# Reordering the per-turn schedule on ScalarE, TensorE and VectorE: attention product of batch b-2 moved behind the scores of batch b, with the m_ps and s_ps waits rearranged

A Trainium2 kernel in raw Bass, reviewed for correctness before it was run.

## The reference

~~~python
import numpy as np
import jax
import jax.numpy as jnp
def _softmax(x, axis=-1):
    return jax.nn.softmax(x, axis=axis)
def _gelu(x):
    return jax.nn.gelu(x, approximate=True)
def _silu(x):
    return jax.nn.silu(x)
def _sigmoid(x):
    return jax.nn.sigmoid(x)
def _layernorm(x, axis=-1, eps=1e-05):
    m = jnp.mean(x, axis=axis, keepdims=True)
    v = jnp.var(x, axis=axis, keepdims=True)
    return (x - m) / jnp.sqrt(v + eps)
def _scatter_add(tgt, idx, src, axis=0):
    return tgt.at[idx].add(src)
def _segment_sum(src, seg, n):
    return jax.ops.segment_sum(src, seg, n)
kernel_name = 'mk_xattn_ffn_d1_seqx_r4_373030'
def setup_inputs(seed: int=0):
    np.random.seed(seed)
    _w = jnp.asarray
    def _rec_inputs():
        import jax
        import jax.numpy as jnp
        _rk = jax.random.key(seed)
        x = -0.0002928 + 1 * jax.random.normal(jax.random.fold_in(_rk, 1), (16, 256, 256), jnp.float32)
        _lenS = 256 - jax.random.randint(jax.random.fold_in(_rk, 7), (16,), 0, max(1, 256 // 4) + 1, jnp.int32)
        _lenS2 = 77 - jax.random.randint(jax.random.fold_in(_rk, 8), (16,), 0, max(1, 77 // 4) + 1, jnp.int32)
        _ctx_1024P = jax.random.normal(jax.random.fold_in(_rk, 11), (16, 16, 256), jnp.float32)
        _ctx_1024c = jax.random.dirichlet(jax.random.fold_in(_rk, 511), 0.3 * jnp.ones((16,), jnp.float32), (16, 77))
        _ctx_1024t = jnp.einsum('bsk,bkd->bsd', _ctx_1024c, _ctx_1024P)
        _ctx_1024t = _ctx_1024t * jax.lax.rsqrt(jnp.mean(jnp.square(_ctx_1024t)) + 1e-12) * 0.953939
        ctx_1024 = -1.39393e-06 + 0.999914 * (_ctx_1024t + 0.3 * jax.random.normal(jax.random.fold_in(_rk, 611), (16, 77, 256), jnp.float32))
        return (x, ctx_1024)
    x, ctx_1024 = _rec_inputs()
    def _L0_xattn_setup():
        import jax, jax.numpy as jnp
        import numpy as np
        D_MODEL = 256
        N_HEADS = 16
        HEAD_DIM = D_MODEL // N_HEADS
        def sparsemax(x):
            x = x - jnp.max(x, axis=-1, keepdims=True)
            zs = -jnp.sort(-x, axis=-1)
            L = x.shape[-1]
            rho = jnp.arange(1, L + 1, dtype=x.dtype)
            cssv = jnp.cumsum(zs, axis=-1) - 1.0
            support = zs > cssv / rho
            k = jnp.maximum(jnp.sum(support, axis=-1, keepdims=True), 1)
            tau = jnp.take_along_axis(cssv, k - 1, axis=-1) / k.astype(x.dtype)
            return jnp.clip(x - tau, 0.0)
        def _split_heads(x):
            B, L, _ = x.shape
            return x.reshape(B, L, N_HEADS, HEAD_DIM).transpose(0, 2, 1, 3)
        key = jax.random.key(seed)
        ks = jax.random.split(key, 11)
        B, L = (2, 512)
        s = 0.02
        inp = {'q': jax.random.normal(ks[0], (B, L, D_MODEL), jnp.float32), 'k': jax.random.normal(ks[1], (B, L, D_MODEL), jnp.float32), 'v': jax.random.normal(ks[2], (B, L, D_MODEL), jnp.float32), 'Wq': jax.random.normal(ks[3], (D_MODEL, D_MODEL), jnp.float32) * s, 'bq': jnp.zeros((D_MODEL,), jnp.float32), 'Wk': jax.random.normal(ks[4], (D_MODEL, D_MODEL), jnp.float32) * s, 'bk': jnp.zeros((D_MODEL,), jnp.float32), 'Wv': jax.random.normal(ks[5], (D_MODEL, D_MODEL), jnp.float32) * s, 'bv': jnp.zeros((D_MODEL,), jnp.float32), 'Wo': jax.random.normal(ks[6], (D_MODEL, D_MODEL), jnp.float32) * s, 'bo': jnp.zeros((D_MODEL,), jnp.float32)}
        return inp
    _L0_xattn_all = _L0_xattn_setup()
    _L0_xattn_in = {k: v for k, v in _L0_xattn_all.items() if k in ('Wq', 'bq', 'Wk', 'bk', 'Wv', 'bv', 'Wo', 'bo')}
    del _L0_xattn_all
    def _L0_ffn_setup():
        import jax, jax.numpy as jnp
        import numpy as np
        E = 8
        K = 2
        D = 256
        H = 256
        B, T = (2, 256)
        key = jax.random.key(seed)
        ks = jax.random.split(key, 6)
        s = 0.02
        return {'x': jax.random.normal(ks[0], (B, T, D), dtype=jnp.float32), 'gate_w': jax.random.normal(ks[1], (E, D), dtype=jnp.float32) * s, 'lb_bias': jnp.zeros((E,), dtype=jnp.float32), 'w1': jax.random.normal(ks[2], (E, H, D), dtype=jnp.float32) * s, 'w2': jax.random.normal(ks[3], (E, D, H), dtype=jnp.float32) * s, 'cfc': jax.random.normal(ks[4], (H, D), dtype=jnp.float32) * s, 'cproj': jax.random.normal(ks[5], (D, H), dtype=jnp.float32) * s}
    _L0_ffn_all = _L0_ffn_setup()
    _L0_ffn_in = {k: v for k, v in _L0_ffn_all.items() if k in ('gate_w', 'lb_bias', 'w1', 'w2', 'cfc', 'cproj')}
    del _L0_ffn_all
    return {'x': x, 'ctx_1024': ctx_1024, 'L0_xattn_Wq': _L0_xattn_in['Wq'], 'L0_xattn_bq': _L0_xattn_in['bq'], 'L0_xattn_Wk': _L0_xattn_in['Wk'], 'L0_xattn_bk': _L0_xattn_in['bk'], 'L0_xattn_Wv': _L0_xattn_in['Wv'], 'L0_xattn_bv': _L0_xattn_in['bv'], 'L0_xattn_Wo': _L0_xattn_in['Wo'], 'L0_xattn_bo': _L0_xattn_in['bo'], 'L0_ffn_gate_w': _L0_ffn_in['gate_w'], 'L0_ffn_lb_bias': _L0_ffn_in['lb_bias'], 'L0_ffn_w1': _L0_ffn_in['w1'], 'L0_ffn_w2': _L0_ffn_in['w2'], 'L0_ffn_cfc': _L0_ffn_in['cfc'], 'L0_ffn_cproj': _L0_ffn_in['cproj']}
def reference(x, ctx_1024, L0_xattn_Wq, L0_xattn_bq, L0_xattn_Wk, L0_xattn_bk, L0_xattn_Wv, L0_xattn_bv, L0_xattn_Wo, L0_xattn_bo, L0_ffn_gate_w, L0_ffn_lb_bias, L0_ffn_w1, L0_ffn_w2, L0_ffn_cfc, L0_ffn_cproj):
    import jax
    import jax.numpy as jnp
    def _L0_xattn_ref(q, k, v, Wq, bq, Wk, bk, Wv, bv, Wo, bo):
        import jax, jax.numpy as jnp
        import numpy as np
        D_MODEL = 256
        N_HEADS = 16
        HEAD_DIM = D_MODEL // N_HEADS
        def sparsemax(x):
            x = x - jnp.max(x, axis=-1, keepdims=True)
            zs = -jnp.sort(-x, axis=-1)
            L = x.shape[-1]
            rho = jnp.arange(1, L + 1, dtype=x.dtype)
            cssv = jnp.cumsum(zs, axis=-1) - 1.0
            support = zs > cssv / rho
            k = jnp.maximum(jnp.sum(support, axis=-1, keepdims=True), 1)
            tau = jnp.take_along_axis(cssv, k - 1, axis=-1) / k.astype(x.dtype)
            return jnp.clip(x - tau, 0.0)
        def _split_heads(x):
            B, L, _ = x.shape
            return x.reshape(B, L, N_HEADS, HEAD_DIM).transpose(0, 2, 1, 3)
        qh = _split_heads(q @ Wq + bq)
        kh = _split_heads(k @ Wk + bk)
        vh = _split_heads(v @ Wv + bv)
        scale = HEAD_DIM ** (-0.5)
        scores = jnp.einsum('bhqd,bhkd->bhqk', qh, kh) * scale
        attn = sparsemax(scores)
        out = jnp.einsum('bhqk,bhkd->bhqd', attn, vh)
        B, L = (q.shape[0], q.shape[1])
        out = out.transpose(0, 2, 1, 3).reshape(B, L, D_MODEL)
        return out @ Wo + bo
    def _L0_ffn_ref(x, gate_w, lb_bias, w1, w2, cfc, cproj):
        import jax, jax.numpy as jnp
        import numpy as np
        E = 8
        K = 2
        D = 256
        H = 256
        B, T = (2, 256)
        Bx, Tx, Dx = x.shape
        logits = jnp.einsum('btd,ed->bte', x, gate_w)
        _, idx = jax.lax.top_k(logits + lb_bias, K)
        sel_logits = jnp.take_along_axis(logits, idx, axis=-1)
        w = jax.nn.sigmoid(sel_logits)
        w = w / (jnp.sum(w, axis=-1, keepdims=True) + 1e-06)
        xf = x.reshape(-1, Dx)
        idxf = idx.reshape(-1, K)
        wf = w.reshape(-1, K)
        onehot = jax.nn.one_hot(idxf, E, dtype=wf.dtype)
        we = jnp.einsum('nke,nk->ne', onehot, wf)
        hidden = jnp.square(jax.nn.relu(jnp.einsum('nd,ehd->neh', xf, w1)))
        expert_out = jnp.einsum('neh,edh->ned', hidden, w2)
        moe_out = jnp.einsum('ned,ne->nd', expert_out, we).reshape(Bx, Tx, Dx)
        sh = jnp.square(jax.nn.relu(jnp.einsum('btd,hd->bth', x, cfc)))
        shared = jnp.einsum('bth,dh->btd', sh, cproj)
        return moe_out + shared
    x = x + _L0_xattn_ref(_layernorm(x, axis=-1), ctx_1024, ctx_1024, L0_xattn_Wq, L0_xattn_bq, L0_xattn_Wk, L0_xattn_bk, L0_xattn_Wv, L0_xattn_bv, L0_xattn_Wo, L0_xattn_bo)
    x = x + _L0_ffn_ref(_layernorm(x, axis=-1), L0_ffn_gate_w, L0_ffn_lb_bias, L0_ffn_w1, L0_ffn_w2, L0_ffn_cfc, L0_ffn_cproj)
    return x
_drawn_inputs = setup_inputs
def setup_inputs(seed=0):
    import zlib
    import numpy as np
    out = dict(_drawn_inputs(seed))
    spreads = {'L0_xattn_bq': (0.0, 0.466),
     'L0_xattn_bk': (0.0, 2.0),
     'L0_xattn_bv': (0.0, 0.1),
     'L0_xattn_bo': (0.0, 0.1),
     'L0_ffn_lb_bias': (0.0, 2.0)}
    factors = {'L0_ffn_gate_w': 8.248}
    for name, (base, spread) in spreads.items():
        noise = np.random.default_rng([zlib.crc32(name.encode()), seed]).standard_normal(out[name].shape)
        drawn = base * np.exp(spread * noise) if base else spread * noise
        out[name] = jnp.asarray(drawn.astype(out[name].dtype))
    for name, factor in factors.items():
        out[name] = (out[name] * factor).astype(out[name].dtype)
    return out
~~~

## The kernel before

This version passed the check below.

Parts that the change does not touch are left out, as marked.

~~~python
from contextlib import ExitStack
import concourse.bass as bass
import numpy as np
from concourse import mybir
F32 = mybir.dt.float32
BF16 = mybir.dt.bfloat16
I32 = mybir.dt.int32
U32 = mybir.dt.uint32
ALU = mybir.AluOpType
ACT = mybir.ActivationFunctionType
AX = mybir.AxisListType
P = 128
NK = 77
NH = 16
DH = 16
D = 256
KC = D // P
T = 2
TOK = T * P
E = 8
SW = 80
ROUNDS = 4
SPARE = 18
BANK = 512
SB = 3
ORDER = (8, 0, 1, 2, 3, 4, 5, 6, 7)
EXPERTS = E + 1
LN_EPS = 1e-5
class Signal:
    def __init__(self, sem, per):
        self.sem, self.per = sem, per
    def at(self, b, k=None):
        k = self.per if k is None else max(k, 0)
        value = (b + 1) * self.per + k
        return max(value, 0) if isinstance(value, int) else value
def xattn_moe_kernel(nc, x, ctx_in, wq, wk, wv, wo, bq, bk, bv, bo, gate_w, lb_bias, w1, w2, cfc, cproj,
                     ident_in, head_of_in, iota_in, keep_in, inv_k_in, out):
    NB = x.shape[0]
    sw_dram = nc.dram_tensor("sw_scratch", [E, TOK], F32, kind="Internal").ap()
    with ExitStack() as stack:
        def sb(name, shape, dt=F32):
            return stack.enter_context(nc.sbuf_tensor(name, shape, dt))
        def ps(name, shape):
            return stack.enter_context(nc.psum_tensor(name, shape, F32))
        signals = []
        def sig(name, per=1):
            signals.append(Signal(stack.enter_context(nc.semaphore(name)), per))
            return signals[-1]
        def plain(name):
            return stack.enter_context(nc.semaphore(name))
# ... lines 51 to 76 left out
        S = sb("S", [P, 2, T, NH, NK])
# ... lines 78 to 91 left out
        OT = sb("OT", [P, KC, TOK])
# ... lines 93 to 117 left out
        sw_stored, sw_spread, out_stored = sig("sw_stored", 16), sig("sw_spread", 16), sig("out_stored", 16)
        ctxT_done, ctxT_taken = sig("ctxT_done"), sig("ctxT_taken")
        k_done, k_taken = sig("k_done"), sig("k_taken")
        v_done, v_taken = sig("v_done"), sig("v_taken", 2)
        xT_done, xT_taken = sig("xT_done", T), sig("xT_taken", T)
        q_done, q_taken = sig("q_done", KC), sig("q_taken", KC)
        o_done, o_taken = sig("o_done", T), sig("o_taken", T)
        late_done, late_taken = sig("late_done"), sig("late_taken")
        wo_done, x1_done = sig("wo_done", T), sig("x1_done", T)
# ... lines 127 to 129 left out
        k_diag_ready = sig("k_diag_ready")
        s_done, s_taken = sig("s_done", T), sig("s_taken", T)
        veps_ready, rstd_ready, xn_ready = sig("veps_ready", T), sig("rstd_ready"), sig("xn_ready", T)
        ln_chain = sig("ln_chain", 2 * T)
# ... lines 134 to 160 left out
        N_ATT_LOADS = 4 + 10
        N_CONSTS = 7
        def turns(eng, turn, first=None):
            turn(0, 0, 1, new=True)
            if first is not None:
                first()
            turn(1, 1, 0, new=True, mid=True)
            turn(2, 0, 1, new=True, mid=True, late=True)
            with eng.Fori(3, NB - 1, 2) as b:
                turn(b, 1, 0, new=True, mid=True, late=True, old=True)
                turn(b + 1, 0, 1, new=True, mid=True, late=True, old=True)
            turn(NB - 1, 1, 0, new=True, mid=True, late=True, old=True)
            turn(NB, 0, 1, mid=True, late=True, old=True)
            turn(NB + 1, 1, 0, late=True, old=True)
            turn(NB + 2, 0, 1, old=True)
        @block.sync
        def _(sp):
# ... lines 178 to 214 left out
            turn(2, 0, 1, new=True, late=True)
            with sp.Fori(3, NB - 3, 2) as b:
                turn(b, 1, 0, new=True, late=True, old=True)
                turn(b + 1, 0, 1, new=True, late=True, old=True)
            for b in range(NB - 3, NB + 3):
                turn(b, b % 2, 1 - b % 2, new=b < NB - 1, late=b < NB + 2, old=True)
            sp.wait_ge(out_stored.sem, out_stored.at(NB - 1))
        @block.gpsimd
        def _(pool):
# ... lines 224 to 237 left out
            def new_rstd(b):
                pool.wait_ge(veps_ready.sem, veps_ready.at(b))
                pool.tensor_tensor(ln_rstd[:], ln_veps[:], neg_half_pow[:], ALU.pow).then_inc(rstd_ready.sem, 1)
            def new_keys(b):
                pool.wait_ge(k_taken.sem, k_taken.at(b))
                pool.wait_ge(s_done.sem, s_done.at(b - 1))
# ... lines 244 to 253 left out
            def subtract(b, p, r, t):
                if r:
                    pool.wait_ge(tau_ready.sem, tau_ready.at(b, r))
                else:
                    pool.wait_ge(tau_first.sem, tau_first.at(b, t + 1))
                    pool.wait_ge(relu_done.sem, relu_done.at(b - 1, rt(ROUNDS, t)))
# ... lines 260 to 265 left out
            def late_weight_roots(m):
                pool.wait_ge(w_ready.sem, w_ready.at(m))
                pool.wait_ge(swT_done.sem, swT_done.at(m - 1))
                pool.tensor_tensor(sw[:].rearrange("p t e -> p (t e)"), wnorm[:].rearrange("p t e -> p (t e)"),
                                   half_pow[:], ALU.pow).then_inc(sw_ready.sem, 1)
            def turn(b, p, q, new=False, mid=False, late=False, old=False):
                if new:
                    new_rstd(b)
                    new_keys(b)
                if mid:
                    for t in range(T):
                        subtract(b - 1, q, 2, t)
                    for t in range(T):
                        subtract(b - 1, q, 3, t)
                if late:
                    late_rstd(b - 2)
                if mid:
                    for t in range(T):
                        subtract(b - 1, q, 4, t)
# ... lines 285 to 295 left out
        def _(act):
# ... lines 297 to 304 left out
            def pair(bank):
                return m_ps[:, bank, 0:2 * P].rearrange("p (k n) -> p k n", k=2)
            def new_context(b):
                act.wait_ge(ctxT_done.sem, ctxT_done.at(b))
                act.wait_ge(v_done.sem, v_done.at(b - 1))
                act.activation(ctxT[:], m_ps[:, 0, 0:KC * NK].rearrange("p (k n) -> p k n", k=KC),
                               ACT.Copy).then_inc(ctxT_taken.sem, 1)
            def new_keys(b):
                act.wait_ge(k_done.sem, k_done.at(b))
                act.wait_ge(k_diag_ready.sem, k_diag_ready.at(b - 1))
# ... lines 315 to 317 left out
                last.then_inc(k_taken.sem, 1)
            def new_turned(b):
                act.wait_ge(q_done.sem, q_done.at(b - 1))
                for t in range(T):
                    act.wait_ge(xT_done.sem, xT_done.at(b, t + 1))
                    act.activation(xnT[:, :, t * P:(t + 1) * P], pair(1 - t), ACT.Copy).then_inc(xT_taken.sem, 1)
            def new_queries(b):
                act.wait_ge(s_done.sem, s_done.at(b - 1))
                for c in range(KC):
                    act.wait_ge(q_done.sem, q_done.at(b, c + 1))
                    act.activation(qT[:, c], m_ps[:, 1 - c, 0:TOK], ACT.Identity, bias=bq_sb[:, c:c + 1]
                                   ).then_inc(q_taken.sem, 1)
            def new_scores(b, p, t):
                act.wait_ge(s_done.sem, s_done.at(b, t + 1))
                act.wait_ge(attn_checked.sem, attn_checked.at(b - 2))
# ... lines 333 to 335 left out
                act.activation(flat[:, 12 * NK:], s_ps[:, 2, 0:4 * NK], ACT.Copy, scale=DH ** -0.5
                               ).then_inc(s_taken.sem, 1)
            def sign_relu(b, r, t):
                act.wait_ge(over_ready.sem, over_ready.at(b, rt(r, t)))
                if r:
                    act.wait_ge(signs_folded.sem, signs_folded.at(b, rt(r - 1, t)))
                else:
                    act.wait_ge(signs_folded.sem, signs_folded.at(b - 1, rt(ROUNDS - 1, t)))
                act.activation(signs[:, t, :, 0:NK], over[:, t], ACT.Sign).then_inc(sign_done.sem, 1)
                act.wait_ge(sign_done.sem, sign_done.at(b, rt(r, t)))
                act.activation(over[:, t], over[:, t], ACT.Relu).then_inc(relu_done.sem, 1)
            def mid_attention(m, t):
                act.wait_ge(over_ready.sem, over_ready.at(m, rt(ROUNDS, t)))
                act.wait_ge(aT_done.sem, aT_done.at(m - 1))
                act.activation(attn[:, t], over[:, t], ACT.Relu).then_inc(relu_done.sem, 1)
            def late_product(m, t):
                for i in range(4):
                    n = 4 * t + i
                    act.wait_ge(aT_done.sem, aT_done.at(m, n + 1))
                    act.wait_ge(o_done.sem, o_done.at(m - 1, t + 1))
                    act.activation(attnT[:, t, 4 * i:4 * i + 4, :],
                                   s_ps[0:NK, n % SB, :].rearrange("p (h n) -> p h n", h=4),
                                   ACT.Copy).then_inc(aT_taken.sem, 1)
                act.wait_ge(o_done.sem, o_done.at(m, t + 1))
                act.wait_ge(wo_done.sem, wo_done.at(m - 1))
                act.activation(OT[:, :, t * P:(t + 1) * P], pair(t), ACT.Copy).then_inc(o_taken.sem, 1)
            def late_turned(m, p):
                act.wait_ge(l1_done.sem, l1_done.at(m - 2))
                for t in range(T):
                    act.wait_ge(x1T_done.sem, x1T_done.at(m, t + 1))
                    act.activation(x1nT[:, p, :, t * P:(t + 1) * P], pair(t), ACT.Copy).then_inc(x1T_taken.sem, 1)
            def late_sigmoids(m):
                act.wait_ge(logits_done.sem, logits_done.at(m))
                act.wait_ge(w_ready.sem, w_ready.at(m - 1))
                act.activation(sigm[:].rearrange("p t e -> p (t e)"), m_ps[:, 0, 0:T * E],
                               ACT.Sigmoid).then_inc(logits_sigm.sem, 1)
            def late_roots(f):
                act.wait_ge(swT_done.sem, swT_done.at(f))
                act.wait_ge(sw_stored.sem, sw_stored.at(f - 1))
                act.activation(swT[:], m_ps[0:E, 1, 0:TOK], ACT.Copy).then_inc(swT_taken.sem, 1)
            def old_square(f, i):
                act.wait_ge(gated.sem, gated.at(f, i + 1))
                act.wait_ge(l2_done.sem, l2_done.at(f, i - 1))
                act.activation(hid[:, i % 2], g[:, i % 2], ACT.Square).then_inc(hid_ready.sem, 1)
            def turn(b, p, q, new=False, mid=False, late=False, old=False):
                def square(i):
                    if old:
                        old_square(b - 3, i)
                if mid:
                    sign_relu(b - 1, 1, 0)
                if new:
                    new_context(b)
                if mid:
                    sign_relu(b - 1, 1, 1)
                if new:
                    new_keys(b)
                if late:
                    late_product(b - 2, 0)
                square(0)
                if new:
                    new_turned(b)
                    new_queries(b)
                if late:
                    late_product(b - 2, 1)
                square(1)
                if new:
                    new_scores(b, p, 0)
                if mid:
                    sign_relu(b - 1, 2, 0)
                square(2)
                if mid:
                    sign_relu(b - 1, 2, 1)
                if new:
                    new_scores(b, p, 1)
                square(3)
                if late:
                    late_turned(b - 2, p)
                square(4)
                if mid:
                    sign_relu(b - 1, 3, 0)
                    sign_relu(b - 1, 3, 1)
                square(5)
                if late:
                    late_sigmoids(b - 2)
                if mid:
                    mid_attention(b - 1, 0)
                square(6)
                if mid:
                    mid_attention(b - 1, 1)
                if late:
                    late_roots(b - 2)
                square(7)
                if new:
                    sign_relu(b, 0, 0)
                    sign_relu(b, 0, 1)
                square(8)
            turns(act, turn)
        @block.tensor
        def _(pe):
            pe.wait_ge(w_att, 16 * N_ATT_LOADS)
            pe.wait_ge(consts, N_CONSTS)
            def late_roots(f):
                pe.wait_ge(sw_ready.sem, sw_ready.at(f))
                pe.wait_ge(x1T_taken.sem, x1T_taken.at(f, 2))
                for t in range(T):
                    last = pe.transpose(m_ps[0:E, 1, t * P:(t + 1) * P], sw[:, t, :], ident[:])
                last.then_inc(swT_done.sem, 1)
            def new_context(b):
                pe.wait_ge(ctx_loaded.sem, ctx_loaded.at(b))
                pe.wait_ge(gate_chain.sem, gate_chain.at(b - 3, 1))
                pe.wait_ge(v_taken.sem, v_taken.at(b - 1))
                for k in range(KC):
                    last = pe.transpose(m_ps[:, 0, k * NK:(k + 1) * NK], ctx_sb[:, k * P:(k + 1) * P],
                                        ident[0:NK, 0:NK])
                last.then_inc(ctxT_done.sem, 1)
            def new_keys(b):
                pe.wait_ge(ctxT_taken.sem, ctxT_taken.at(b))
                pe.wait_ge(late_taken.sem, late_taken.at(b - 2))
                for c in range(KC):
                    for k in range(KC):
                        last = pe.matmul(m_ps[:, 1, c * NK:(c + 1) * NK], wk_sb[:, k, c * P:(c + 1) * P],
                                         ctxT[:, k, :], start=(k == 0), stop=(k == KC - 1))
                last.then_inc(k_done.sem, 1)
            def new_values(b):
                pe.wait_ge(q_taken.sem, q_taken.at(b))
                for k in range(KC):
                    last = pe.matmul(m_ps[0:NK, 0, 0:D], ctxT[:, k, :], wv_sb[:, k, :],
                                     start=(k == 0), stop=(k == KC - 1))
                last.then_inc(v_done.sem, 1)
            def new_turned(b, late):
                pe.wait_ge(k_taken.sem, k_taken.at(b))
                for t in range(T):
                    pe.wait_ge(xn_ready.sem, xn_ready.at(b, t + 1))
                    if t == 1 and late:
                        pe.wait_ge(o_taken.sem, o_taken.at(b - 2, 1))
                    for k in range(KC):
                        last = pe.transpose(m_ps[:, 1 - t, k * P:(k + 1) * P], xn[:, t, k * P:(k + 1) * P], ident[:])
                    last.then_inc(xT_done.sem, 1)
            def new_queries(b):
                pe.wait_ge(xT_taken.sem, xT_taken.at(b))
                for c in range(KC):
                    for k in range(KC):
                        last = pe.matmul(m_ps[:, 1 - c, 0:TOK], wq_sb[:, k, c * P:(c + 1) * P], xnT[:, k, :],
                                         start=(k == 0), stop=(k == KC - 1))
                    last.then_inc(q_done.sem, 1)
            def new_scores(b, t):
                pe.wait_ge(q_taken.sem, q_taken.at(b))
                pe.wait_ge(k_diag_ready.sem, k_diag_ready.at(b))
                if t:
                    pe.wait_ge(s_taken.sem, s_taken.at(b, t))
                else:
                    pe.wait_ge(aT_taken.sem, aT_taken.at(b - 2))
                for c, h0, n, bank, col in ((0, 0, 6, 0, 0), (0, 6, 2, 1, 0), (1, 0, 4, 1, 2), (1, 4, 4, 2, 0)):
                    last = pe.matmul(s_ps[:, bank, col * NK:(col + n) * NK], qT[:, c, t * P:(t + 1) * P],
                                     k_diag[:, c, h0:h0 + n, :].rearrange("p h k -> p (h k)"),
                                     start=True, stop=True)
                last.then_inc(s_done.sem, 1)
            def mid_unsettled(m, late):
                pe.wait_ge(late_known.sem, late_known.at(m))
                if late:
                    pe.wait_ge(swT_taken.sem, swT_taken.at(m - 1))
                pe.matmul(m_ps[0:1, 1, 0:1], late_any[:], ones[:], start=True, stop=True).then_inc(late_done.sem, 1)
            def late_product(m, p, t, new):
                pe.wait_ge(attn_checked.sem, attn_checked.at(m))
                if new and t == 0:
                    pe.wait_ge(ctxT_taken.sem, ctxT_taken.at(m + 2))
                elif new:
                    pe.wait_ge(q_taken.sem, q_taken.at(m + 2, 1))
                elif t == 0:
                    pe.wait_ge(gate_chain.sem, gate_chain.at(m - 1, 1))
                pe.wait_ge(s_taken.sem, s_taken.at(m + 1 if new else NB - 1))
                for i in range(4):
                    n = 4 * t + i
                    pe.wait_ge(aT_taken.sem, aT_taken.at(m, n - SB + 1))
                    for j in range(4):
                        last = pe.transpose(s_ps[0:NK, n % SB, j * P:(j + 1) * P], attn[:, t, 4 * i + j, :], ident[:])
                    last.then_inc(aT_done.sem, 1)
                for i in range(4):
                    pe.wait_ge(aT_taken.sem, aT_taken.at(m, 4 * t + i + 1))
                    for j in (0, 2, 1, 3):
                        h = 4 * i + j
                        c, quad = h // 8, h % 8 // 2
                        last = pe.matmul(m_ps[32 * quad:32 * quad + 32, t, c * P:(c + 1) * P], v_pad[:, p, h, :],
                                         attnT[:, t, h, :], start=(h % 2 == 0), stop=(h % 2 == 1))
                last.then_inc(o_done.sem, 1)
            def late_output(m, new):
                if new:
                    pe.wait_ge(v_taken.sem, v_taken.at(m + 2))
                for t in range(T):
                    pe.wait_ge(o_taken.sem, o_taken.at(m, t + 1))
                    for c in range(KC):
                        last = pe.matmul(m_ps[:, t, 0:D], OT[:, c, t * P:(t + 1) * P], wo_sb[:, c, :],
                                         start=(c == 0), stop=(c == KC - 1))
                    last.then_inc(wo_done.sem, 1)
            def late_turned(m):
                for t in range(T):
                    pe.wait_ge(x1n_ready.sem, x1n_ready.at(m, t + 1))
                    for k in range(KC):
                        last = pe.transpose(m_ps[:, t, k * P:(k + 1) * P], x1n[:, t, k * P:(k + 1) * P], ident[:])
                    last.then_inc(x1T_done.sem, 1)
            def late_route(m, p):
# ... lines 537 to 544 left out
                pe.wait_ge(gated.sem, gated.at(f, i - 1))
                for c in range(KC):
                    for k in range(KC):
                        last = pe.matmul(h_ps[:, i % 2, c, :], w1_sb[:, e, k, c * P:(c + 1) * P], x1nT[:, p, k, :],
                                         start=(k == 0), stop=(k == KC - 1))
                last.then_inc(l1_done.sem, 1)
            def layer2(f, i):
                e = ORDER[i]
                pe.wait_ge(hid_ready.sem, hid_ready.at(f, i + 1))
                if i == 0:
                    pe.wait_ge(y_ready.sem, y_ready.at(f - 1))
                for t in range(T):
                    for c in range(KC):
                        last = pe.matmul(y_ps[:, t, :], hid[:, i % 2, c, t * P:(t + 1) * P], w2_sb[:, e, c, :],
                                         start=(i == 0 and t == 0 and c == 0),
                                         stop=(i == EXPERTS - 1 and c == KC - 1), skip_group_check=True)
                last.then_inc(l2_done.sem, 1)
            def turn(b, p, q, new=False, mid=False, late=False, old=False):
                def l1(i):
                    if old:
                        layer1(b - 3, q, i)
                def l2(i):
                    if old:
                        layer2(b - 3, i)
                l1(0)
                if new:
                    new_context(b)
                l1(1)
                if new:
                    new_keys(b)
                if late:
                    late_product(b - 2, p, 0, new)
                if new:
                    new_turned(b, late)
                l2(0)
                if new:
                    new_queries(b)
                l1(2)
                if late:
                    late_product(b - 2, p, 1, new)
                if new:
                    new_values(b)
                l2(1)
                if new:
                    new_scores(b, 0)
                l1(3)
                if late:
                    late_output(b - 2, new)
                l2(2)
                if new:
                    new_scores(b, 1)
                l1(4)
                l2(3)
                if late:
                    late_turned(b - 2)
                l1(5)
                l2(4)
                if late:
                    late_route(b - 2, p)
                l1(6)
                l2(5)
                l1(7)
                l2(6)
                if late:
                    late_roots(b - 2)
                l1(8)
                if mid:
                    mid_unsettled(b - 1, late)
                l2(7)
                l2(8)
            turns(pe, turn, lambda: pe.wait_ge(w_ffn, 16 * 5))
        @block.vector
        def _(dve):
            dve.wait_ge(w_att, 16 * N_ATT_LOADS)
            dve.wait_ge(consts, N_CONSTS)
            def norm_stats(b, t, src, stats, mv, veps, chain, ready):
                dve.bn_stats(stats[:, t], src).then_inc(chain.sem, 1)
                dve.wait_ge(chain.sem, chain.at(b, 2 * t + 1))
                stand(dve)
                dve.bn_aggr(mv[:, t], stats[:, t]).then_inc(chain.sem, 1)
                dve.wait_ge(chain.sem, chain.at(b, 2 * t + 2))
                dve.tensor_scalar(veps[:, t:t + 1], mv[:, t, 1:2], LN_EPS, None, ALU.add).then_inc(ready.sem, 1)
            def normalise(t, dst, src, mv, rstd, ready):
                dve.tensor_scalar(dst[:, t], src, mv[:, t, 0:1], rstd[:, t:t + 1],
                                  ALU.subtract, ALU.mult).then_inc(ready.sem, 1)
            def new_stats(b, p):
                dve.wait_ge(x_loaded[p], x_loads(b))
                for t in range(T):
                    norm_stats(b, t, x_sb[:, p, t], ln_stats, ln_mv, ln_veps, ln_chain, veps_ready)
            def new_norm(b, p):
                dve.wait_ge(rstd_ready.sem, rstd_ready.at(b))
                dve.wait_ge(xT_done.sem, xT_done.at(b - 1))
                for t in range(T):
                    normalise(t, xn, x_sb[:, p, t], ln_mv, ln_rstd, xn_ready)
            def new_values(b, p):
                dve.wait_ge(v_done.sem, v_done.at(b))
                dve.wait_ge(o_done.sem, o_done.at(b - 2))
                src = m_ps[0:NK, 0, 0:D].rearrange("p (a j d) -> p a j d", j=2, d=DH)
                bias = bv_sb[:].rearrange("p (a j d) -> p a j d", j=2, d=DH)
                for j in range(2):
                    dst = v_pad[:, p].rearrange("p (a j) d -> p a j d", j=2)[:, :, j, j * DH:(j + 1) * DH]
                    dve.tensor_tensor(dst, src[:, :, j, :], bias[:, :, j, :], ALU.add).then_inc(v_taken.sem, 1)
            def new_tau(b, p, t):
                dve.wait_ge(s_taken.sem, s_taken.at(b, t + 1))
                stand(dve)
                for h in range(NH):
# ... lines 651 to 659 left out
                dve.tensor_reduce(tau[:, p, t], bounds[:, t].rearrange("p (h k) -> p h k", k=8), AX.X, ALU.max
                                  ).then_inc(tau_first.sem, 1)
            def newton(b, p, r, between):
                n0 = 4 * r
                for t in range(T):
# ... lines 665 to 675 left out
                dve.wait_ge(newton_chain.sem, newton_chain.at(b, n0 + 1))
                dve.tensor_reduce(den[:], fold_b[:], AX.X, ALU.add).then_inc(newton_chain.sem, 1)
                dve.wait_ge(newton_chain.sem, newton_chain.at(b, n0 + 2))
                dve.reciprocal(rden[:], den[:]).then_inc(newton_chain.sem, 1)
                dve.wait_ge(newton_chain.sem, newton_chain.at(b, n0 + 3))
                dve.scalar_tensor_tensor(step[:], fsum[:], -1.0, rden[:], ALU.add, ALU.mult
                                         ).then_inc(newton_chain.sem, 1)
                dve.wait_ge(newton_chain.sem, newton_chain.at(b, n0 + 4))
                dve.scalar_tensor_tensor(flat(tau[:, p]), step[:], 2.0, flat(tau[:, p]), ALU.mult, ALU.add
                                         ).then_inc(tau_ready.sem, 1)
            def flat(ap):
                return ap.rearrange("p t h -> p (t h)")
            def mid_check(m, p):
                tau_m = flat(tau[:, p])
                dve.wait_ge(tau_ready.sem, tau_ready.at(m))
                dve.scalar_tensor_tensor(tol[:], tau_m, -1.0, tau_m, ALU.mult, ALU.max).then_inc(late_chain.sem, 1)
                for t in range(T):
                    dve.wait_ge(relu_done.sem, relu_done.at(m, rt(ROUNDS, t)))
                    dve.tensor_reduce(fsum[:, t * NH:(t + 1) * NH], attn[:, t], AX.X, ALU.add
                                      ).then_inc(f_summed.sem, 1)
                dve.wait_ge(late_chain.sem, late_chain.at(m, 1))
                dve.tensor_scalar(tol[:], tol[:], 1.0, 5e-7, ALU.max, ALU.mult).then_inc(late_chain.sem, 1)
                dve.wait_ge(late_chain.sem, late_chain.at(m, 2))
                dve.tensor_tensor(tol[:], tol[:], den[:], ALU.mult).then_inc(late_chain.sem, 1)
                dve.wait_ge(late_chain.sem, late_chain.at(m, 3))
                dve.wait_ge(f_summed.sem, f_summed.at(m))
                dve.scalar_tensor_tensor(late[:], fsum[:], -1.0, tol[:], ALU.add, ALU.is_gt
                                         ).then_inc(late_chain.sem, 1)
                dve.wait_ge(late_chain.sem, late_chain.at(m, 4))
                dve.tensor_reduce(late_any[:], late[:], AX.X, ALU.add).then_inc(late_known.sem, 1)
            def late_settle(m, p):
                dve.wait_ge(late_done.sem, late_done.at(m))
                dve.tensor_copy(late_count[:], m_ps[0:1, 1, 0:1]).then_inc(late_taken.sem, 1)
                dve.wait_ge(late_taken.sem, late_taken.at(m))
                stand(dve)
                count = dve.value_load(late_count[0:1, 0:1], min_val=0, max_val=P * T * NH)
                with dve.If(count > 0):
                    spare_steps(p)
                dve.engine_nop().then_inc(attn_checked.sem, 1)
            def spare_steps(p):
                all_s, all_r = (a.rearrange("p t h k -> p (t h) k") for a in (S[:, p], attn[:]))
                tau_m = flat(tau[:, p])
                tau_row = tau_m.rearrange("p (h o) -> p h o", o=1).broadcast_to([P, T * NH, NK])
                K = 9
                with dve.Fori(0, SPARE) as s:
                    dve.tensor_tensor(all_r, all_s, tau_row, ALU.subtract).then_inc(spare_step, 1)
                    dve.wait_ge(spare_step, s * K + 1)
                    dve.tensor_scalar(all_r, all_r, 0.0, None, ALU.max).then_inc(spare_step, 1)
                    dve.wait_ge(spare_step, s * K + 2)
                    dve.tensor_reduce(spare_f[:], all_r, AX.X, ALU.add).then_inc(spare_step, 1)
                    dve.wait_ge(spare_step, s * K + 3)
                    dve.tensor_tensor(all_r, all_s, tau_row, ALU.is_gt).then_inc(spare_step, 1)
                    dve.wait_ge(spare_step, s * K + 4)
                    dve.tensor_reduce(spare_n[:], all_r, AX.X, ALU.add).then_inc(spare_step, 1)
                    dve.wait_ge(spare_step, s * K + 5)
                    dve.tensor_scalar(spare_n[:], spare_n[:], 1.0, None, ALU.max).then_inc(spare_step, 1)
                    dve.wait_ge(spare_step, s * K + 6)
                    dve.reciprocal(spare_r[:], spare_n[:]).then_inc(spare_step, 1)
                    dve.wait_ge(spare_step, s * K + 7)
                    dve.scalar_tensor_tensor(spare_f[:], spare_f[:], -1.0, spare_r[:], ALU.add, ALU.mult
                                             ).then_inc(spare_step, 1)
                    dve.wait_ge(spare_step, s * K + 8)
                    dve.tensor_tensor(tau_m, tau_m, spare_f[:], ALU.add).then_inc(spare_step, 1)
                    dve.wait_ge(spare_step, s * K + 9)
                    stand(dve)
                dve.tensor_tensor(all_r, all_s, tau_row, ALU.subtract).then_inc(spare_step, 1)
                dve.wait_ge(spare_step, SPARE * K + 1)
                dve.tensor_scalar(all_r, all_r, 0.0, None, ALU.max).then_inc(spare_step, 1)
                dve.wait_ge(spare_step, SPARE * K + 2)
                dve.sem_clear(spare_step)
# ... lines 746 to 757 left out
            def late_gate(m):
# ... lines 759 to 775 left out
                for t in range(T):
                    last = dve.tensor_scalar(first[:, t], iota[:], best_f[:, t, 0:1], None, ALU.is_equal)
                last.then_inc(gate_chain.sem, 1)
                dve.wait_ge(gate_chain.sem, gate_chain.at(m, 5))
# ... lines 780 to 785 left out
                dve.wait_ge(gate_chain.sem, gate_chain.at(m, 7))
                dve.tensor_reduce(wsum[:], wsel[:], AX.X, ALU.add).then_inc(gate_chain.sem, 1)
                dve.wait_ge(gate_chain.sem, gate_chain.at(m, 8))
                dve.tensor_scalar(wsum[:], wsum[:], 1e-6, None, ALU.add).then_inc(gate_chain.sem, 1)
                dve.wait_ge(gate_chain.sem, gate_chain.at(m, 9))
                dve.reciprocal(wrec[:], wsum[:]).then_inc(gate_chain.sem, 1)
                dve.wait_ge(gate_chain.sem, gate_chain.at(m, 10))
                dve.wait_ge(sw_ready.sem, sw_ready.at(m - 1))
                dve.tensor_tensor(wnorm[:], wsel[:],
                                  wrec[:].rearrange("p (t o) -> p t o", o=1).broadcast_to([P, T, E]),
                                  ALU.mult).then_inc(w_ready.sem, 1)
            def old_gates(f, p, i):
                e = ORDER[i]
                if i == 1:
                    dve.wait_ge(sw_spread.sem, sw_spread.at(f))
                dve.wait_ge(l1_done.sem, l1_done.at(f, i + 1))
                dve.wait_ge(hid_ready.sem, hid_ready.at(f, i - 1))
                dve.scalar_tensor_tensor(g[:, i % 2], h_ps[:, i % 2], 0.0,
                                         sw_all[:, p, e:e + 1, :].broadcast_to([P, KC, TOK]),
                                         ALU.max, ALU.mult).then_inc(gated.sem, 1)
            def old_finish(f, p):
                dve.wait_ge(l2_done.sem, l2_done.at(f))
                dve.wait_ge(out_stored.sem, out_stored.at(f - 1))
                for t in range(T):
                    dve.tensor_tensor(y[:, t], y_ps[:, t, :], x1[:, p, t], ALU.add).then_inc(y_ready.sem, 1)
            def turn(b, p, q, new=False, mid=False, late=False, old=False):
                def gates(i):
                    if old:
                        old_gates(b - 3, q, i)
                if late:
                    late_settle(b - 2, p)
                if new:
                    new_stats(b, p)
                gates(0)
                if new:
                    new_norm(b, p)
                if mid:
                    newton(b - 1, q, 1, lambda: gates(1))
                else:
                    gates(1)
                gates(2)
                if new:
                    new_values(b, p)
                if mid:
                    newton(b - 1, q, 2, lambda: None)
                if new:
                    new_tau(b, p, 0)
                gates(3)
                if late:
                    late_stats(b - 2, p)
                gates(4)
                if late:
                    late_norm(b - 2, p)
                if mid:
                    newton(b - 1, q, 3, lambda: None)
                if new:
                    new_tau(b, p, 1)
                gates(5)
                if late:
                    late_gate(b - 2)
                gates(6)
                if mid:
                    mid_check(b - 1, q)
                gates(7)
                if new:
                    newton(b, p, 0, lambda: gates(8))
                else:
                    gates(8)
                if old:
                    old_finish(b - 3, q)
            turns(dve, turn)
def kernel(**inputs):
    import concourse.bacc as bacc
    from concourse.bass_utils import run_bass_kernel_spmd
    a = {k.replace("L0_xattn_", "").replace("L0_ffn_", ""): np.ascontiguousarray(v) for k, v in inputs.items()}
    def turned(w):
        return np.ascontiguousarray(np.swapaxes(w, -1, -2))
    arrays = {
        "x": a["x"], "ctx": a["ctx_1024"], "wq": a["Wq"], "wk": a["Wk"], "wv": a["Wv"], "wo": a["Wo"],
        "bq": turned(a["bq"].reshape(KC, P)), "bk": turned(a["bk"].reshape(KC, P)), "bv": a["bv"], "bo": a["bo"],
        "gate_w": turned(a["gate_w"]), "lb_bias": a["lb_bias"], "w1": turned(a["w1"]), "w2": turned(a["w2"]),
        "cfc": turned(a["cfc"]), "cproj": turned(a["cproj"]),
        "ident": np.eye(P, dtype=np.float32),
        "head_of": np.repeat(np.eye(8, dtype=np.float32), DH, axis=0),
        "iota": np.tile(np.arange(E, dtype=np.float32), (P, 1)),
        "keep": np.tile(np.array([0] + [1] * 7, np.float32), (P, NH)),
        "inv_k": np.tile((1.0 / np.arange(1, 9)).astype(np.float32), (P, NH)),
    }
    nc = bacc.Bacc("TRN2", target_bir_lowering=False, num_devices=1)
    args = [nc.dram_tensor(f"in_{n}", v.shape, mybir.dt.from_np(v.dtype), kind="ExternalInput").ap()
            for n, v in arrays.items()]
    out = nc.dram_tensor("out_y", a["x"].shape, F32, kind="ExternalOutput").ap()
    xattn_moe_kernel(nc, *args, out)
    r = run_bass_kernel_spmd(nc, [{f"in_{n}": v for n, v in arrays.items()}], core_ids=[0])
    return r.results[0]["out_y"]
~~~

## The change

The change gives each turn a new order, so that the new batch's context, keys, queries and scores run first and the late batch's transposes, attention product, output projection and routing follow. Expert steps are spread between these pieces so that no engine sits idle, and more `gates` calls are placed inside Newton rounds. `late_product` now waits for the new scores to be evacuated, `new_values` waits for the late product's first half to leave bank 0, and the unsettled-row check is split into `late_verdict` and `late_settle`.

~~~diff
--- before.py
+++ after.py
@@ -380,24 +380,20 @@
             def turn(b, p, q, new=False, mid=False, late=False, old=False):
                 def square(i):
                     if old:
                         old_square(b - 3, i)
+                if new:
+                    new_context(b)
                 if mid:
                     sign_relu(b - 1, 1, 0)
                 if new:
-                    new_context(b)
+                    new_keys(b)
+                square(0)
                 if mid:
                     sign_relu(b - 1, 1, 1)
-                if new:
-                    new_keys(b)
-                if late:
-                    late_product(b - 2, 0)
-                square(0)
                 if new:
                     new_turned(b)
                     new_queries(b)
-                if late:
-                    late_product(b - 2, 1)
                 square(1)
                 if new:
                     new_scores(b, p, 0)
                 if mid:
@@ -406,30 +402,34 @@
                 if mid:
                     sign_relu(b - 1, 2, 1)
                 if new:
                     new_scores(b, p, 1)
+                if late:
+                    late_product(b - 2, 0)
                 square(3)
                 if late:
+                    late_product(b - 2, 1)
+                square(4)
+                if mid:
+                    sign_relu(b - 1, 3, 0)
+                square(5)
+                if mid:
+                    sign_relu(b - 1, 3, 1)
+                if late:
                     late_turned(b - 2, p)
-                square(4)
-                if mid:
-                    sign_relu(b - 1, 3, 0)
-                    sign_relu(b - 1, 3, 1)
-                square(5)
+                square(6)
                 if late:
                     late_sigmoids(b - 2)
+                square(7)
                 if mid:
                     mid_attention(b - 1, 0)
-                square(6)
-                if mid:
                     mid_attention(b - 1, 1)
+                square(8)
                 if late:
                     late_roots(b - 2)
-                square(7)
                 if new:
                     sign_relu(b, 0, 0)
                     sign_relu(b, 0, 1)
-                square(8)
             turns(act, turn)
         @block.tensor
         def _(pe):
             pe.wait_ge(w_att, 16 * N_ATT_LOADS)
@@ -455,20 +455,20 @@
                     for k in range(KC):
                         last = pe.matmul(m_ps[:, 1, c * NK:(c + 1) * NK], wk_sb[:, k, c * P:(c + 1) * P],
                                          ctxT[:, k, :], start=(k == 0), stop=(k == KC - 1))
                 last.then_inc(k_done.sem, 1)
-            def new_values(b):
+            def new_values(b, late):
                 pe.wait_ge(q_taken.sem, q_taken.at(b))
+                if late:
+                    pe.wait_ge(o_taken.sem, o_taken.at(b - 2, 1))
                 for k in range(KC):
                     last = pe.matmul(m_ps[0:NK, 0, 0:D], ctxT[:, k, :], wv_sb[:, k, :],
                                      start=(k == 0), stop=(k == KC - 1))
                 last.then_inc(v_done.sem, 1)
-            def new_turned(b, late):
+            def new_turned(b):
                 pe.wait_ge(k_taken.sem, k_taken.at(b))
                 for t in range(T):
                     pe.wait_ge(xn_ready.sem, xn_ready.at(b, t + 1))
-                    if t == 1 and late:
-                        pe.wait_ge(o_taken.sem, o_taken.at(b - 2, 1))
                     for k in range(KC):
                         last = pe.transpose(m_ps[:, 1 - t, k * P:(k + 1) * P], xn[:, t, k * P:(k + 1) * P], ident[:])
                     last.then_inc(xT_done.sem, 1)
             def new_queries(b):
@@ -496,15 +496,12 @@
                     pe.wait_ge(swT_taken.sem, swT_taken.at(m - 1))
                 pe.matmul(m_ps[0:1, 1, 0:1], late_any[:], ones[:], start=True, stop=True).then_inc(late_done.sem, 1)
             def late_product(m, p, t, new):
                 pe.wait_ge(attn_checked.sem, attn_checked.at(m))
-                if new and t == 0:
-                    pe.wait_ge(ctxT_taken.sem, ctxT_taken.at(m + 2))
-                elif new:
-                    pe.wait_ge(q_taken.sem, q_taken.at(m + 2, 1))
-                elif t == 0:
+                if new:
+                    pe.wait_ge(s_taken.sem, s_taken.at(m + 2))
+                else:
                     pe.wait_ge(gate_chain.sem, gate_chain.at(m - 1, 1))
-                pe.wait_ge(s_taken.sem, s_taken.at(m + 1 if new else NB - 1))
                 for i in range(4):
                     n = 4 * t + i
                     pe.wait_ge(aT_taken.sem, aT_taken.at(m, n - SB + 1))
                     for j in range(4):
@@ -571,47 +568,46 @@
                     new_context(b)
                 l1(1)
                 if new:
                     new_keys(b)
-                if late:
-                    late_product(b - 2, p, 0, new)
-                if new:
-                    new_turned(b, late)
+                    new_turned(b)
                 l2(0)
                 if new:
                     new_queries(b)
                 l1(2)
+                if new:
+                    new_scores(b, 0)
+                l2(1)
+                l1(3)
+                if new:
+                    new_scores(b, 1)
+                l2(2)
+                l1(4)
+                if late:
+                    late_product(b - 2, p, 0, new)
+                l2(3)
                 if late:
                     late_product(b - 2, p, 1, new)
                 if new:
-                    new_values(b)
-                l2(1)
-                if new:
-                    new_scores(b, 0)
-                l1(3)
+                    new_values(b, late)
+                l1(5)
                 if late:
                     late_output(b - 2, new)
-                l2(2)
-                if new:
-                    new_scores(b, 1)
-                l1(4)
-                l2(3)
-                if late:
-                    late_turned(b - 2)
-                l1(5)
                 l2(4)
-                if late:
-                    late_route(b - 2, p)
                 l1(6)
                 l2(5)
+                if late:
+                    late_turned(b - 2)
                 l1(7)
+                if late:
+                    late_route(b - 2, p)
                 l2(6)
+                l1(8)
+                l2(7)
                 if late:
                     late_roots(b - 2)
-                l1(8)
                 if mid:
                     mid_unsettled(b - 1, late)
-                l2(7)
                 l2(8)
             turns(pe, turn, lambda: pe.wait_ge(w_ffn, 16 * 5))
         @block.vector
         def _(dve):
@@ -702,11 +698,12 @@
                 dve.scalar_tensor_tensor(late[:], fsum[:], -1.0, tol[:], ALU.add, ALU.is_gt
                                          ).then_inc(late_chain.sem, 1)
                 dve.wait_ge(late_chain.sem, late_chain.at(m, 4))
                 dve.tensor_reduce(late_any[:], late[:], AX.X, ALU.add).then_inc(late_known.sem, 1)
-            def late_settle(m, p):
+            def late_verdict(m):
                 dve.wait_ge(late_done.sem, late_done.at(m))
                 dve.tensor_copy(late_count[:], m_ps[0:1, 1, 0:1]).then_inc(late_taken.sem, 1)
+            def late_settle(m, p):
                 dve.wait_ge(late_taken.sem, late_taken.at(m))
                 stand(dve)
                 count = dve.value_load(late_count[0:1, 0:1], min_val=0, max_val=P * T * NH)
                 with dve.If(count > 0):
@@ -812,11 +809,13 @@
                 def gates(i):
                     if old:
                         old_gates(b - 3, q, i)
                 if late:
+                    late_verdict(b - 2)
+                if new:
+                    new_stats(b, p)
+                if late:
                     late_settle(b - 2, p)
-                if new:
-                    new_stats(b, p)
                 gates(0)
                 if new:
                     new_norm(b, p)
                 if mid:
@@ -824,34 +823,35 @@
                 else:
                     gates(1)
                 gates(2)
                 if new:
+                    new_tau(b, p, 0)
+                if mid:
+                    newton(b - 1, q, 2, lambda: gates(3))
+                else:
+                    gates(3)
+                if new:
+                    new_tau(b, p, 1)
+                gates(4)
+                if new:
                     new_values(b, p)
-                if mid:
-                    newton(b - 1, q, 2, lambda: None)
-                if new:
-                    new_tau(b, p, 0)
-                gates(3)
                 if late:
                     late_stats(b - 2, p)
-                gates(4)
+                gates(5)
                 if late:
                     late_norm(b - 2, p)
                 if mid:
-                    newton(b - 1, q, 3, lambda: None)
-                if new:
-                    new_tau(b, p, 1)
-                gates(5)
+                    newton(b - 1, q, 3, lambda: gates(6))
+                else:
+                    gates(6)
                 if late:
                     late_gate(b - 2)
-                gates(6)
+                gates(7)
                 if mid:
                     mid_check(b - 1, q)
-                gates(7)
-                if new:
-                    newton(b, p, 0, lambda: gates(8))
-                else:
-                    gates(8)
+                gates(8)
+                if new:
+                    newton(b, p, 0, lambda: None)
                 if old:
                     old_finish(b - 3, q)
             turns(dve, turn)
 def kernel(**inputs):
~~~

## The check

The check is the build for the chip, then a run in the instruction-level simulator with its race detector on. The run must end, and the outputs must be finite and agree with the reference within bounds. The ways it can end:

A. it passes
B. a data race: two accesses to the same memory (SBUF, PSUM or DRAM) that nothing orders, a PSUM bank conflict among them
C. a semaphore race: a wait that different increments can meet, or an increment or clear that is not ordered with a wait and can change what the wait sees
D. deadlock or hang: instructions wait on each other for ever, whether the build finds the cycle, the simulator stops, or the run times out
E. NaN or inf turns up in an output or on the way
F. wrong values: finite, but they differ from the reference by more than the check allows
G. a read of memory that was never written or still holds another tile's data, or an access out of bounds
H. the build refuses the kernel: no space, an operand or instruction that the hardware rules do not allow, or a check of the builder such as low-precision accumulation
I. the chip stops the program with an error

## The review, before the run

**s_ps, the place that deserves the least trust.** Two TensorE steps write `s_ps`: `new_scores(b, t)` and the transposes of `late_product(b-2, p, t, new)`. ScalarE reads it in `new_scores` (`s_taken`) and `late_product` (`aT_taken`).

Previously both halves of `late_product(b-2)` came before `new_scores(b, 0)`. The new order is scores first, and the late side was adapted: `pe.wait_ge(s_taken.sem, s_taken.at(m + 2))`, which is `s_taken.at(b)`.

The other side was not adapted. `new_scores` lies between two hunks and keeps, for t = 0, `pe.wait_ge(aT_taken.sem, aT_taken.at(b - 2))`. The increments it asks for now come later in the same turn.

The counts are as follows.
- `late_product` uses n = 0..7 and ScalarE increments `aT_taken` once per n, so `per` is 8.
- `at(b)` is (b+2)·8. First-trip waits such as `v_taken.at(-1)` = `per` passed before, so a signal starts at `per`; here that is 8.
- b = 0 needs `at(-2)` = 0, which is met.
- b = 1 needs `at(-1)` = 8, which is met.
- b = 2 needs `at(0)` = 16. The value is 8, because no `late_product` has run in turns 0 and 1.

The missing eight come from ScalarE's `late_product(0, 0)` and `(0, 1)`. These wait on `aT_done.at(0, n + 1)` from TensorE's `late_product(0, ...)`, which stands behind the blocked `new_scores(2, 0)` in TensorE's in-order program.

ScalarE does not reach its half either, since `new_scores(2, p, 0)` comes first and waits for `s_done.at(2, 1)`. VectorE stops in `new_tau(2, p, 0)` on `s_taken.at(2, 1)`. GpSimd and SP then run dry. Nothing else increments `aT_taken`, so the cycle is closed. `aT_taken.at(b - 3)` would fit the new order. The Trainium skill's "Debugging Trainium Hangs" page lists an unsatisfiable set of semaphore waits as a first cause of a kernel-level hang.

**Could something fail earlier?** Turns 0 and 1 were traced for this.
- m_ps bank 0: context is released by `ctxT_taken` (waited on in `new_keys`). Turned t=1 and queries c=1 are released by `xT_taken` and `q_taken`. Values are released by `v_taken.at(b - 1)` in the next `new_context`. Ordered.
- m_ps bank 1: keys are released by `k_taken`, turned t=0 by `xT_taken`, and queries c=0 by `q_taken`. `mid_unsettled(0)` follows these and is released by `late_taken.at(b - 2)` in `new_keys(2)`. Ordered.
- s_ps in turn 1: `new_scores(1, 0)` follows `q_taken.at(1)`, which ScalarE raises after its score reads of batch 0. This is as in the version that passed.
- ScalarE turn 1: `new_context(1)` now leads and waits on `v_done.at(0)`, already issued in turn 0. No cycle.
- VectorE turn 1: `new_tau(1, 0)` needs ScalarE's scores, which precede `sign_relu(0, 2, 0)`. `newton(0, q, 2)` needs that sign later. No cycle.
- `late_verdict(0)` in turn 2 needs `late_done.at(0)` from turn 1's `mid_unsettled`, so `new_keys(2)` passes.

**Later parts, apart from the hang.**
- `new_values(b, late)` waits on `o_taken.at(b - 2, 1)` before it takes bank 0. `late_output` waits on `v_taken.at(m + 2)` before it takes bank 0 back. Sound.
- `late_product` t=1 takes bank 1 after `s_taken.at(b)`, which implies the queries were read. Sound.
- Gates: `gates(6)` inside the third Newton round needs `l1(6)`, which stands before `late_turned`. `gates(7)` needs `l1(7)`, before `late_route`. No cycle found.
- Drain turns: the dropped `s_taken.at(NB - 1)` is implied by `late_product(NB-3)` of turn NB-1. Sound.
- - Shapes, dtypes, accumulation flags and arithmetic are unchanged, so they bring no new numeric or build-rule risk.

The stop comes in turn 2, before any output of batch 0 exists.

Chances: A 2%, B 2%, C 1%, D 93%, E 0%, F 1%, G 0%, H 1%, I 0%.
Forecast: D.

## The result

The version deadlocked.

~~~text
DeadlockException: Deadlock detected!
simulate(): machine quiescent with 26 timeline(s) still parked — deadlock:
  core 0 I-1810: parked on DeviceAcquire { device: Engine { engine: PE, component: WAIT_STAGE }, role: OTHER, parts: DeviceParts { mask: 65535, mode: 0 } }
  core 0 I-1810: parked on SemWait { wait: SyncWait { sync_type: semaphore, id: 152, ant_name: Some("aT_taken"), wait_mode: sem_ge_imm, wait_value: Some(16), wait_reg: None }, receive_overhead_ns: 29 }
  core 0 I-1811: parked on DeviceAcquire { device: Engine { engine: PE, component: WAIT_STAGE }, role: OTHER, parts: DeviceParts { mask: 65535, mode: 0 } }
  core 0 I-1812: parked on DeviceAcquire { device: Engine { engine: PE, component: WAIT_STAGE }, role: OTHER, parts: DeviceParts { mask: 65535, mode: 0 } }
  core 0 I-1813: parked on DeviceAcquire { device: Engine { engine: PE, component: WAIT_STAGE }, role: OTHER, parts: DeviceParts { mask: 65535, mode: 0 } }
  core 0 I-1816: parked on DeviceAcquire { device: Engine { engine: PE, component: WAIT_STAGE }, role: OTHER, parts: DeviceParts { mask: 65535, mode: 0 } }
  core 0 I-3638: parked on SemWait { wait: SyncWait { sync_type: semaphore, id: 134, ant_name: Some("s_taken"), wait_mode: sem_ge_imm, wait_value: Some(7), wait_reg: None }, receive_overhead_ns: 11 }
  core 0 I-413: parked on SemWait { wait: SyncWait { sync_type: semaphore, id: 141, ant_name: Some("tau_ready"), wait_mode: sem_ge_imm, wait_value: Some(11), wait_reg: None }, receive_overhead_ns: 35 }
  core 0 I-415: parked on DeviceAcquire { device: Engine { engine: Pool, component: WAIT_STAGE }, role: OTHER, parts: DeviceParts { mask: 65535, mode: 0 } }
  core 0 I-417: parked on DeviceAcquire { device: Engine { engine: Pool, component: WAIT_STAGE }, role: OTHER, parts: DeviceParts { mask: 65535, mode: 0 } }
  core 0 I-419: parked on DeviceAcquire { device: Engine { engine: Pool, component: WAIT_STAGE }, role: OTHER, parts: DeviceParts { mask: 65535, mode: 0 } }
  core 0 I-421: parked on DeviceAcquire { device: Engine { engine: Pool, component: WAIT_STAGE }, role: OTHER, parts: DeviceParts { mask: 65535, mode: 0 } }
  core 0 I-423: parked on DeviceAcquire { device: Engine { engine: Pool, component: WAIT_STAGE }, role: OTHER, parts: DeviceParts { mask: 65535, mode: 0 } }
  core 0 I-790: parked on SemWait { wait: SyncWait { sync_type: semaphore, id: 133, ant_name: Some("s_done"), wait_mode: sem_ge_imm, wait_value: Some(7), wait_reg: None }, receive_overhead_ns: 4 }
[cut]
~~~

## The repair

A later version passed the same check. Against the failing version:

~~~diff
--- before.py
+++ after.py
@@ -478,19 +478,19 @@
                         last = pe.matmul(m_ps[:, 1 - c, 0:TOK], wq_sb[:, k, c * P:(c + 1) * P], xnT[:, k, :],
                                          start=(k == 0), stop=(k == KC - 1))
                     last.then_inc(q_done.sem, 1)
             def new_scores(b, t):
                 pe.wait_ge(q_taken.sem, q_taken.at(b))
                 pe.wait_ge(k_diag_ready.sem, k_diag_ready.at(b))
                 if t:
                     pe.wait_ge(s_taken.sem, s_taken.at(b, t))
                 else:
-                    pe.wait_ge(aT_taken.sem, aT_taken.at(b - 2))
+                    pe.wait_ge(aT_taken.sem, aT_taken.at(b - 3))
                 for c, h0, n, bank, col in ((0, 0, 6, 0, 0), (0, 6, 2, 1, 0), (1, 0, 4, 1, 2), (1, 4, 4, 2, 0)):
                     last = pe.matmul(s_ps[:, bank, col * NK:(col + n) * NK], qT[:, c, t * P:(t + 1) * P],
                                      k_diag[:, c, h0:h0 + n, :].rearrange("p h k -> p (h k)"),
                                      start=True, stop=True)
                 last.then_inc(s_done.sem, 1)
             def mid_unsettled(m, late):
                 pe.wait_ge(late_known.sem, late_known.at(m))
                 if late:
                     pe.wait_ge(swT_taken.sem, swT_taken.at(m - 1))
~~~

## Why

The fault is one line of TensorE's `new_scores` that the change left as it was: `pe.wait_ge(aT_taken.sem, aT_taken.at(b - 2))`. The change moved the increments it asks for to a later place in the same turn.

In the earlier version TensorE ran `late_product(b - 2, p, 0, new)` and `late_product(b - 2, p, 1, new)` before `new_scores(b, 0)`. ScalarE likewise ran both its `late_product` halves before `new_scores(b, p, 0)`. After the change, both engines run the scores first.

**The order in turn 2, where `late` is first true:**
- **TensorE:** `new_context(2)`, `new_keys(2)`, `new_turned(2)`, `new_queries(2)`, `new_scores(2, 0)`, `new_scores(2, 1)`, then `late_product(0, p, 0, new)`.
- **ScalarE:** through `new_queries(2)`, then `new_scores(2, p, 0)`; `late_product(0, 0)` comes after `new_scores(2, p, 1)`.

**The arithmetic.** For b = 2 the wait is `aT_taken.at(0)`, which `Signal.at` makes 2 · `per`. The tool prints `wait_value: Some(16)`, so `per` is 8, which agrees with n = 0..7 in `late_product`. No `late_product` runs in turns 0 and 1. The waits of turns 0 and 1 ask for at most 8. The eight increments from 8 to 16 come only from ScalarE's `late_product(0, ...)`, which needs `aT_done` from TensorE's transposes. Those transposes stand behind the parked wait.

**The other printed waits fit:**
- `s_done` at 7 is `s_done.at(2, 1)`: ScalarE in `new_scores(2, p, 0)`.
- `s_taken` at 7 is `s_taken.at(2, 1)`. TensorE also has this wait, in `new_scores(2, 1)`, but TensorE is held at the earlier wait. The parked one is therefore VectorE in `new_tau(2, p, 0)`.
- `tau_ready` at 11 fits GpSimd's `subtract(1, q, 3, 0)`, if `tau_ready` counts four per batch. It needs `newton(1, q, 2, ...)`, which stands after `new_tau(2, p, 0)` on VectorE.

**The repair** is that one line, now `aT_taken.at(b - 3)`. For b = 2 it asks for 8. For b = 3 it asks for 16, which `late_product(0, ...)` supplies in turn 2.

It is a cure. In the new order, from b = 3 on, the last earlier user of `s_ps` before `new_scores(b, 0)` is `late_product(b - 3, ...)` of the turn before. TensorE has already waited for all eight of its copies, because the last wait in the product loop is `pe.wait_ge(aT_taken.sem, aT_taken.at(m, 4 * t + i + 1))` at t = 1, i = 3, which is `at(m, 8)`. From b = 3 on, the repaired wait states a real dependency but does not hold anything. In the other direction, `pe.wait_ge(s_taken.sem, s_taken.at(m + 2))` keeps the late transposes out of `s_ps` until the new scores are copied. The repaired version passed with the race detector on.

The `late_verdict` split, the `gates` moves and the new wait in `new_values` are unchanged by the repair and are not the cause.

**Not settled:** the log shows 14 of the 26 parked timelines, the semaphore's value at the stop is not printed, and the declarations of `aT_taken` and `tau_ready` are left out. Whether the new schedule is faster is not shown.

## On a chip

It would hang on a chip too (not run): each engine's program has the same order there, and no printed instruction outside the cycle raises `aT_taken`. The "Debugging Trainium Hangs" page of the Trainium skill names unsatisfiable semaphore waits as a cause of kernel-level hangs, and says that an execute that outlives its time limit is reported as `NRT_TIMEOUT` or as status 1204. The rest follows from the code.

## The review in hindsight

The review was right in letter, turn and line. What decided it was looking at a function that lay between two hunks: the late side had been given `s_taken.at(m + 2)`, so the opposite wait in `new_scores` had to change as well, and it had not. It then put numbers on it, "b = 2 needs `at(0)` = 16. The value is 8", and the tool printed that 16.

It also named the parked waits of ScalarE (`s_done.at(2, 1)`) and VectorE (`s_taken.at(2, 1)`) that appear in the log, and the value `at(b - 3)` that the repair uses.

One point it did not take up: whether `at(b - 3)` is enough to keep `s_ps` safe. The `at(m, 4 * t + i + 1)` wait inside `late_product` shows that TensorE has already seen all eight copies by then. The review proposed the value without showing this. The forecast did not depend on it.

## What to carry to other kernels

When two users of one buffer swap places within a loop turn, check the index of both waits between them: where the buffer has one copy, as here, the user that now comes second has to be ordered behind this turn's release, and the one that now comes first behind the previous turn's. Check the functions the diff does not touch, because a wait left alone can ask for increments that now stand behind it in the same engine's program. Put numbers into the first trip on which the moved step runs, and count who can still raise the semaphore.
